# A change to a kernel

A Trainium2 kernel in raw Bass. Each change is traced through the code before it is run; then its result is given, and at the end why.

## The inputs

From the reference program:

~~~python
kernel_name = 'mk_adaln_d1_jaxref_r4_d2d41f'
~~~

The reference program's inputs, by name, type and shape:

~~~text
L0_attn_X: float32 [4, 512, 512]
L0_attn_W_in: float32 [512, 1536]
L0_attn_b_in: float32 [1536]
L0_attn_W_out: float32 [512, 512]
L0_attn_b_out: float32 [512]
L0_attn_gamma: float32 [512]
L0_attn_beta: float32 [512]
L0_ffn_W_up: float32 [512, 512]
L0_ffn_W_down: float32 [512, 512]
L0_ffn_W_gate: float32 [8, 512]
L0_ffn_W_expert: float32 [512, 512]
L0_c: float32 [4, 512]
L0_wmod: float32 [512, 3072]
~~~

## The kernel

This version passes the check below. Parts that the changes do not touch are left out, as marked.

~~~python
import concourse.bass as bass
from concourse import mybir
from contextlib import ExitStack
P = 128
B, S, D = 4, 512, 512
NT = S // P
NC = D // P
ROT = D // 4
NE = 8
NCOMP = 6
EPS = 1e-5
MIN_GATE = 0.25
IDENTITY_WEIGHT = 0.5
COL_GAMMA, COL_BETA, COL_BQ, COL_C, COL_WG = 0, NC, 2 * NC, 3 * NC, 3 * NC + NC * B
COLS = COL_WG + NC * NE
WK, WV, WQ, WO = range(4)
WUP, WEXP, WDOWN = WK, WV, WQ
KV_BANKS = ((0, 1), (2, 3))
Q_BANKS = (4, 5, 0, 1)
O_BANKS = (2, 3, 4, 5)
U_BANKS = (4, 5)
E_BANKS = (0, 1, 2, 3)
D_BANKS = (4, 5)
T_BANKS = (6, 7)
SMALL_BANK = 7
def build(nc, X, cols, ident, rot, w, wmod, brow, out):
    f32 = mybir.dt.float32
    f32r = mybir.dt.float32r
    ALU = mybir.AluOpType
    ACT = mybir.ActivationFunctionType
# ... lines 31 to 34 left out
    ROW_CA, ROW_SA, ROW_GA, ROW_GB = range(4)
    mod_rows = nc.dram_tensor("mod_rows", (4, B, D), f32, kind="Internal").ap()
    ctx = ExitStack()
    with ctx:
        def sb(name, shape, dt=f32):
            return ctx.enter_context(nc.sbuf_tensor(name, shape, dt))
        def sem(name):
            return ctx.enter_context(nc.semaphore(name))
        w_hi = sb("w_hi", [P, 4, NC, D], f32r)
        w_lo = sb("w_lo", [P, 4, NC, D], f32r)
# ... lines 45 to 67 left out
        gate_rows = tmp[0:B, 0:2]
        sign = kv[0:B, :, 1, :]
        gate_abs = tmp[0:B, 2:4]
# ... lines 71 to 107 left out
        ps = ctx.enter_context(nc.psum_tensor("ps", [P, 8, 512], f32))
# ... lines 109 to 113 left out
        sa_w = [sem(f"sa_w{k}") for k in range(NC)]
        wkv_in = [[sem(f"wkv_in{k}{i}") for i in range(2)] for k in range(NC)]
        w_in = [sem(f"w_in{i}") for i in range(7)]
        row_out = sem("row_out")
        ca_in = sem("ca_in")
        ga_in = sem("ga_in")
        gb_in = sem("gb_in")
        waits_done = sem("waits_done")
        cst = sem("cst")
        c_exp = sem("c_exp")
        c_steps = sem("c_steps")
        wg_hi_s = sem("wg_hi_s")
        mod_ps = sem("mod_ps")
        mod_sb = sem("mod_sb")
        whi_kv = sem("whi_kv")
        whi = sem("whi")
        wlo = sem("wlo")
        wlo_k, wlo_v = sem("wlo_k"), sem("wlo_v")
        ident_in = sem("ident_in")
        g2_s = sem("g2_s")
        gate_out = sem("gate_out")
        lg_t = sem("lg_t")
        lg_ps2 = sem("lg_ps2")
        bc_ps = sem("bc_ps")
        afold = sem("afold")
        xst_s, xmv_s, xve_s, xrs_s = (sem(n) for n in ("xst_s", "xmv_s", "xve_s", "xrs_s"))
        xnm_s = sem("xnm_s")
# ... lines 141 to 161 left out
        FREE_NSQ, FREE_RNM, FREE_ACC, FREE_O, FREE_DY = 4, 2, 1, NT, 4
        def wait(eng, s, v):
            if not (isinstance(v, int) and v <= 0):
                eng.wait_ge(s, v)
        def tok(b, t):
            return bass.ds((b * NT + t) * D, D)
        def x_slot(b):
            return xs[:, b * NT * D:(b + 1) * NT * D]
        def wait_apart(eng, s, v):
            eng.wait_ge(s, v)
            eng.sem_inc(waits_done, 1)
        N_CONST = 3 * 16
        W_ORDER = (WK, WV, WQ, WO, WUP, WEXP, WDOWN)
        w_raw = (stage[:, 0, :], stage[:, 1, :], x_slot(2), stage[:, 0, :], stage[:, 1, :], stage[:, 0, :], stage[:, 1, :])
        @block.sync
        def _(sp):
# ... lines 178 to 181 left out
            for k in range(NC):
                sp.dma_start(x_slot(3)[:, k * D:(k + 1) * D], wmod[0][:, k * D:(k + 1) * D]).then_inc(sa_w[k], 16)
            sp.dma_start(x_slot(1), wmod[2]).then_inc(wm_in[2], 16)
            sp.dma_start(gate_bc[:], wmod[4]).then_inc(wm_in[4], 16)
            sp.dma_start(idn[:], ident).then_inc(ident_in, 16)
            sp.wait_ge(mod_ps, 1)
            sp.dma_start(x_slot(2), wmod[5]).then_inc(wm_in[5], 16)
            sp.wait_ge(mod_ps, 2)
            sp.dma_start(x_slot(3), wmod[3]).then_inc(wm_in[3], 16)
            for k in range(NC):
                for i in range(2):
                    sp.dma_start(w_raw[i][:, k * D:(k + 1) * D], w[i][:, k * D:(k + 1) * D]).then_inc(wkv_in[k][i], 16)
            sp.wait_ge(mod_sb, 2)
            sp.dma_start(mod_rows[ROW_CA], rows[:, 0, :]).then_inc(row_out, 16)
            sp.dma_start(mod_rows[ROW_SA], rows[:, 1, :]).then_inc(row_out, 16)
            sp.dma_start(bkv_bc[:].rearrange("p a d -> p (a d)"), brow[0:1, 0:2 * D].to_broadcast([P, 2 * D])).then_inc(const_in, 16)
            sp.dma_start(rot_sb[:], rot).then_inc(const_in, 16)
            sp.dma_start(bo_bc[:], brow[0:1, 2 * D:3 * D].to_broadcast([P, D])).then_inc(const_in, 16)
            sp.wait_ge(mod_sb, 6)
            sp.dma_start(mod_rows[ROW_GA], gate_rows[:, 0, :]).then_inc(gate_out, 16)
            sp.dma_start(mod_rows[ROW_GB], gate_rows[:, 1, :]).then_inc(gate_out, 16)
            def load_x(b):
                sp.wait_ge(x_in, b * 16)
                sp.dma_start(x_slot(b).rearrange("p (t d) -> p t d", t=NT), x_batch[b]).then_inc(x_in, 16)
            def load_modulation(b):
                sp.wait_ge(h1_s, b * NT)
                sp.dma_start(ca_bc[:], mod_rows[ROW_CA, bass.ds(b, 1), :].to_broadcast([P, D])).then_inc(ca_in, 16)
                sp.dma_start(sa_bc[:], mod_rows[ROW_SA, bass.ds(b, 1), :].to_broadcast([P, D])).then_inc(ca_in, 16)
            load_x(1)
            sp.wait_ge(gate_out, 32)
            for b in range(B):
                sp.dma_start(gate_bc[:, b * D:(b + 1) * D],
                             mod_rows[ROW_GA, b:b + 1, :].to_broadcast([P, D])).then_inc(ga_in, 16)
            sp.wait_ge(mod_ps, 5)
            sp.dma_start(w_raw[2], w[2]).then_inc(w_in[2], 16)
            sp.wait_ge(wlo_k, NC)
            sp.dma_start(w_raw[3], w[3]).then_inc(w_in[3], 16)
            sp.wait_ge(row_out, 32)
            load_modulation(1)
            sp.wait_ge(wlo, 1)
            load_x(2)
            sp.wait_ge(mod_ps, 6)
            load_x(3)
            sp.wait_ge(wlo_v, NC)
            sp.dma_start(w_raw[4], w[4]).then_inc(w_in[4], 16)
            with sp.Fori(2, B) as b:
                load_modulation(b)
            sp.wait_ge(wlo, 2)
            sp.dma_start(w_raw[5], w[5]).then_inc(w_in[5], 16)
            sp.wait_ge(wlo, 3)
            sp.dma_start(w_raw[6], w[6]).then_inc(w_in[6], 16)
            sp.wait_ge(o_y, B * NT + FREE_O)
            for b in range(B):
                sp.dma_start(gate_bc[:, b * D:(b + 1) * D],
                             mod_rows[ROW_GB, b:b + 1, :].to_broadcast([P, D])).then_inc(gb_in, 16)
            with sp.Fori(0, B * NT) as i:
                sp.wait_ge(out_s, i + 1)
# ... lines 239 to 241 left out
        @block.gpsimd
        def _(pool):
            def power(dst, src, n, s):
                nc.gpsimd.tensor_tensor(dst, src, expo[:, 0:n], ALU.pow).then_inc(s, 1)
            def rstd_x(g):
                pool.wait_ge(xve_s, g + 1)
                power(xrs[:], xve[:], NT, xrs_s)
            def rstd_h(g, t0, n):
                pool.wait_ge(hve_s, g * NT + t0 + n)
                wait(pool, z_s, g * NT)
                nc.gpsimd.tensor_tensor(hrs[:, t0:t0 + n], hve[:, t0:t0 + n], expo[:, 0:n], ALU.pow).then_inc(hrs_s, n)
            def low_k(k):
                pool.wait_ge(whi_kv, 2 * k + 1)
                nc.gpsimd.tensor_tensor(w_lo[:, WK, k, :], w_raw[0][:, k * D:(k + 1) * D],
                                        w_hi[:, WK, k, :].bitcast(f32), ALU.subtract).then_inc(wlo_k, 1)
            def weight(b, t):
                pool.wait_ge(nsq_s, (b * NT + t) * 2 + 2 + FREE_NSQ)
                power(rnm[:, t % 2, :], nsq[:, t % 2, :], 2, rnm_s)
                pool.wait_ge(rnm_s, b * NT + t + 1 + FREE_RNM)
                nc.gpsimd.tensor_tensor(wgt[:, t % 2:t % 2 + 1], rnm[:, t % 2, 0:1], rnm[:, t % 2, 1:2],
                                        ALU.mult).then_inc(wgt_s, 1)
            def residual(g, t):
                base = (g * NT + t) * 3
                h = h1[:, t * D:(t + 1) * D]
                pool.wait_ge(z_s, g * NT + t + 1)
                nc.gpsimd.tensor_tensor(h, h, bo_bc[:], ALU.add).then_inc(r_s, 1)
                wait_apart(pool, r_s, base + 1)
                nc.gpsimd.tensor_tensor(h, h, gate_bc[:, bass.ds(g * D, D)], ALU.mult).then_inc(r_s, 1)
                wait_apart(pool, r_s, base + 2)
                nc.gpsimd.tensor_tensor(xs[:, tok(g, t)], xs[:, tok(g, t)], h, ALU.add).then_inc(r_s, 1)
            def attention_out(b, t):
                wait_apart(pool, o_y, b * NT + t + 1 + FREE_O)
                if t == 0:
                    wait_apart(pool, r_s, (b * NT + NT) * 3)
                nc.gpsimd.tensor_tensor(xs[:, tok(b, t)], xs[:, tok(b, t)], tmp[:, t, :], ALU.add).then_inc(x2_s, 1)
            def scale_rows(g, t):
                pool.wait_ge(xn_s, g * NT + t + 1)
                pool.wait_ge(r_s, ((g - 1) * NT + t + 1) * 3)
                if t == 0:
                    pool.wait_ge(ca_in, g * 32)
                nc.gpsimd.tensor_tensor(h1[:, t * D:(t + 1) * D], z[:, t, :], ca_bc[:], ALU.mult).then_inc(scaled_s, 1)
            def attention(b, last):
                weight(b, 0)
                residual(b, 1)
                weight(b, 1)
                residual(b, 2)
                rstd_h(b + 1, 0, NT) if last else rstd_x(b + 1)
                weight(b, 2)
                residual(b, 3)
                weight(b, 3)
                if not last:
                    for t in range(NT):
                        scale_rows(b + 1, t)
                    rstd_h(b + 1, 0, 2)
                    rstd_h(b + 1, 2, 2)
                    residual(b + 1, 0)
                for t in range(NT):
                    attention_out(b, t)
            pool.sem_inc(rnm_s, FREE_RNM)
            pool.wait_ge(cst, 4)
            rstd_x(0)
            rstd_h(0, 0, 2)
            rstd_h(0, 2, 2)
            for k in range(NC):
                low_k(k)
            pool.wait_ge(ga_in, B * 16)
            pool.wait_ge(const_in, N_CONST)
            residual(0, 0)
            with pool.Fori(0, B - 1) as b:
                attention(b, False)
            attention(B - 1, True)
            def ffn_out(b, t):
                n = b * NT + t
                wait_apart(pool, d_y, n * 2 + 2 + FREE_DY)
                nc.gpsimd.tensor_tensor(xs[:, tok(b, t)], xs[:, tok(b, t)], tmp[:, t, :], ALU.add).then_inc(out_s, 1)
            with pool.Fori(0, B - 1) as b:
# ... lines 318 to 323 left out
        def _(act):
            def split_hi(i):
                act.wait_ge(w_in[i], 16)
                if i == 4:
                    act.wait_ge(kv_ps, B * NT)
                if i == 6:
                    act.wait_ge(q_ps, B * NC)
                nc.scalar.activation(w_hi[:, W_ORDER[i]].rearrange("p k n -> p (k n)"), w_raw[i], ACT.Copy).then_inc(whi, 1)
            def norm_sums(b, t):
                act.wait_ge(kv_sb, b * NT + t + 1)
                act.wait_ge(rnm_s, b * NT + t - 1 + FREE_RNM)
                for i in range(2):
                    act.wait_ge(nsq_s, (b * NT + t) * 2 + i + FREE_NSQ)
                    nc.scalar.activation(sqj[:], kv[:, t % 2, i, :], ACT.Square,
                                         accum_out=nsq[:, t % 2, i:i + 1]).then_inc(nsq_s, 1)
            def split_hi_kv(k):
                for i in range(2):
                    act.wait_ge(wkv_in[k][i], 16)
                    nc.scalar.activation(w_hi[:, W_ORDER[i], k, :], w_raw[i][:, k * D:(k + 1) * D],
                                         ACT.Copy).then_inc(whi_kv, 1)
            def normalise_x(g, t0, n):
                act.wait_ge(xnm_s, g + 1)
                wait(act, t_ps, g * NC)
                for t in range(t0, t0 + n):
                    nc.scalar.activation(z[:, t, :], xs[:, tok(g, t)], ACT.Identity, bias=xnm[:, t:t + 1],
                                         scale=xrs[:, t:t + 1]).then_inc(xn_s, 1)
            def normalise(g, t0, n):
                act.wait_ge(hnm_s, g * NT + t0 + n)
                if t0 == 0:
                    wait(act, t_ps, g * NC)
                for t in range(t0, t0 + n):
                    src = h1[:, t * D:(t + 1) * D] if first_ln(g) else xs[:, tok(g_off(g), t)]
                    nc.scalar.activation(z[:, t, :], src, ACT.Identity, bias=hnm[:, t:t + 1],
                                         scale=hrs[:, t:t + 1]).then_inc(z_s, 1)
            def t_evac(g, c, ffn, after_q=False):
                n = g * NC + c
                act.wait_ge(t_ps, n + 1)
                if after_q and c < 2:
                    act.wait_ge(q_los, n - 1)
                else:
                    wait(act, t_los, n - 1)
                if ffn:
                    j = bass.ds((g - B) * NC + c, 1)
                    scale, bias = cb_col[:, j], sb_col[:, j]
                else:
                    scale, bias = col[:, COL_GAMMA + c:COL_GAMMA + c + 1], col[:, COL_BETA + c:COL_BETA + c + 1]
                nc.scalar.activation(full[:, c % 2, :], ps[:, T_BANKS[c % 2], :], ACT.Identity,
                                     bias=bias, scale=scale).then_inc(t_full, 1)
                act.wait_ge(t_full, n + 1)
                nc.scalar.activation(t_hi[:, c, :], full[:, c % 2, :], ACT.Copy).then_inc(t_his, 1)
            def q_evac(b, c):
                n = b * NC + c
                act.wait_ge(q_ps, n + 1)
                if c == 0:
                    act.wait_ge(ab_sb, b + 1)
                if c >= 2:
                    act.wait_ge(q_los, n - 1)
                else:
                    act.wait_ge(t_los, n + 3)
                nc.scalar.activation(full[:, c % 2, :], ps[:, Q_BANKS[c], :], ACT.Identity,
                                     bias=ab_col[:, c:c + 1], scale=a_col[:, c:c + 1]).then_inc(q_full, 1)
                act.wait_ge(q_full, n + 1)
                nc.scalar.activation(g_hi[:, c, :], full[:, c % 2, :], ACT.Copy).then_inc(q_his, 1)
            def u_evac(b, c):
                act.wait_ge(u_ps, b * NC + c + 1)
                nc.scalar.activation(g_hi[:, c, :], ps[:, U_BANKS[c % 2], :], ACT.Relu).then_inc(u_his, 1)
            def e_evac(b, t):
                act.wait_ge(e_ps, b * NT + t + 1)
                if t == 0:
                    act.wait_ge(rsum_s, b + 1)
                act.wait_ge(d_y, (b * NT + t - 2) * 2 + 1 + FREE_DY)
                nc.scalar.activation(es[:, t % 2, :], ps[:, E_BANKS[t], :], ACT.Copy,
                                     scale=rsum[:, t:t + 1]).then_inc(es_s, 1)
            def attention(b, last):
                for t in range(NT):
                    if isinstance(b, int) and b == 0 and t == 1:
                        split_hi(2)
                    norm_sums(b, t)
                    if t >= 2 and not last:
                        normalise_x(b + 1, t * 2 - 4, 2)
                if isinstance(b, int) and b == 0:
                    split_hi(3)
                state["first"] = not last
                if last:
                    split_hi(4)
                    split_hi(5)
                    normalise(b + 1, 0, NT)
                for c in range(NC):
                    q_evac(b, c)
                if not last:
                    normalise(b + 1, 0, 2)
                    normalise(b + 1, 2, 2)
                for c in range(NC):
                    if c == 0:
                        act.wait_ge(q_ps, b * NC + NC)
                    t_evac(b + 1, c, last, after_q=True)
            state = {"first": True}
            def first_ln(g):
                return state["first"]
            def g_off(g):
                return g - B
            act.sem_inc(nsq_s, FREE_NSQ)
            act.wait_ge(col_in, 16)
            nc.scalar.activation(sc_t[:, 0, :], col[:, COL_C:COL_C + NC * B], ACT.Exp, scale=-1.0).then_inc(c_exp, 1)
            nc.scalar.activation(wg_r[:, :, 0:NE], col[:, COL_WG:COLS].rearrange("p (k e) -> p k e", k=NC),
                                 ACT.Copy).then_inc(wg_hi_s, 1)
            normalise_x(0, 0, NT)
            normalise(0, 0, 2)
            normalise(0, 2, 2)
            split_hi_kv(0)
            for c in range(NC):
                t_evac(0, c, False)
                if c < NC - 1:
                    split_hi_kv(c + 1)
                if c == 0:
                    act.wait_ge(mod_ps, 5)
                    nc.scalar.activation(gate_rows, ps[0:B, 4:6, :], ACT.Copy, scale=2.0).then_inc(g2_s, 1)
            act.wait_ge(mod_sb, 7)
            attention(0, False)
            with act.Fori(1, B - 1) as b:
                attention(b, False)
            attention(B - 1, True)
            split_hi(6)
            def ffn(b, last):
                act.wait_ge(lg_ps, b + 1)
                nc.scalar.activation(lgt[:], ps[0:2 * NE, SMALL_BANK, :], ACT.Copy).then_inc(lg_t, 1)
                for c in range(NC):
                    u_evac(b, c)
                    if c == 1:
                        act.wait_ge(top_s, b * 5 + 5)
                        nc.scalar.activation(tex[:], tdif[:], ACT.Exp).then_inc(ex_s, 1)
                if not last:
                    normalise(b + B + 1, 0, NT)
                for c in range(NC):
                    if not last:
# ... lines 459 to 471 left out
        def _(dve):
            v = nc.vector
            def split_lo(i):
                dve.wait_ge(whi, i - 1)
                if i == 4:
                    dve.wait_ge(kv_ps, B * NT)
                r = W_ORDER[i]
                v.tensor_tensor(w_lo[:, r].rearrange("p k n -> p (k n)"), w_raw[i],
                                w_hi[:, r].rearrange("p k n -> p (k n)").bitcast(f32), ALU.subtract).then_inc(wlo, 1)
            def x_stats(g, t0, n):
                if t0 == 0:
                    dve.wait_ge(x_in, g * 16 + 16)
                for t in range(t0, t0 + n):
                    v.bn_stats(xst[:, t, :], xs[:, tok(g, t)]).then_inc(xst_s, 1)
            def x_aggr(g):
                for t in range(NT):
                    wait_apart(dve, xst_s, g * NT + t + 1)
                    v.bn_aggr(xmv[:, t, :], xst[:, t, :]).then_inc(xmv_s, 1)
                dve.wait_ge(xmv_s, g * NT + NT)
                v.tensor_scalar(xve[:], xmv[:, :, 1], EPS, None, ALU.add).then_inc(xve_s, 1)
            def x_shift(g):
                dve.wait_ge(xrs_s, g + 1)
                v.scalar_tensor_tensor(xnm[:], xmv[:, :, 0], -1.0, xrs[:], ALU.mult, ALU.mult).then_inc(xnm_s, 1)
            def h_row(g, t):
                n = g * NT + t
                h = h1[:, t * D:(t + 1) * D]
                if isinstance(g, int) and g == 0:
                    dve.wait_ge(scaled0_s, t + 1)
                    v.tensor_tensor(h, h, ps[:, 3, :], ALU.add).then_inc(h1_s, 1)
                else:
                    dve.wait_ge(scaled_s, n + 1 - NT)
                    v.tensor_tensor(h, h, sa_bc[:], ALU.add).then_inc(h1_s, 1)
            def h_stats(g, t):
                dve.wait_ge(h1_s, g * NT + t + 1)
                v.bn_stats(hst[:, t, :], h1[:, t * D:(t + 1) * D]).then_inc(hst_s, 1)
            def x2_rows(g, t):
                if t == 0:
                    wait_apart(dve, x2_s, (g - B + 1) * NT)
                v.bn_stats(hst[:, t, :], xs[:, tok(g - B, t)]).then_inc(hst_s, 1)
            def h_aggr(g, t0, n):
                for t in range(t0, t0 + n):
                    wait_apart(dve, hst_s, g * NT + t + 1)
                    v.bn_aggr(hmv[:, t, :], hst[:, t, :]).then_inc(hmv_s, 1)
                dve.wait_ge(hmv_s, g * NT + t0 + n)
                v.tensor_scalar(hve[:, t0:t0 + n], hmv[:, t0:t0 + n, 1], EPS, None, ALU.add).then_inc(hve_s, n)
            def h_shift(g, t0, n):
                dve.wait_ge(hrs_s, g * NT + t0 + n)
                v.scalar_tensor_tensor(hnm[:, t0:t0 + n], hmv[:, t0:t0 + n, 0], -1.0, hrs[:, t0:t0 + n],
                                       ALU.mult, ALU.mult).then_inc(hnm_s, n)
            def t_split(g, c):
                dve.wait_ge(t_his, g * NC + c + 1)
                v.tensor_tensor(t_lo[:, c, :], full[:, c % 2, :], t_hi[:, c, :].bitcast(f32),
                                ALU.subtract).then_inc(t_los, 1)
            def kv_rows(b, t):
                n = b * NT + t
                pair = KV_BANKS[t % 2]
                dve.wait_ge(kv_ps, n + 1)
                dve.wait_ge(nsq_s, (n - 1) * 2 + FREE_NSQ)
                v.tensor_tensor(kv[:, t % 2], ps[:, pair[0]:pair[0] + 2, :], bkv_bc[:], ALU.add).then_inc(kv_sb, 1)
            def kv_products(b, t):
                n = b * NT + t
                k, val = kv[:, t % 2, 0, :], kv[:, t % 2, 1, :]
                dve.wait_ge(kv_sb, n + 1)
                v.tensor_tensor(cross[:, 0:ROT], k[:, 0:ROT], val[:, ROT:2 * ROT], ALU.mult).then_inc(kcross, 1)
                v.tensor_tensor(cross[:, ROT:2 * ROT], k[:, ROT:2 * ROT], val[:, 0:ROT], ALU.mult).then_inc(kcross, 1)
                dve.wait_ge(kacc, n + FREE_ACC)
                v.tensor_tensor(prod[:, 0:D], k, val, ALU.mult).then_inc(kprod, 1)
                dve.wait_ge(kcross, n * 2 + 2)
                v.tensor_tensor(prod[:, D + ROT:D + 2 * ROT], cross[:, 0:ROT], cross[:, ROT:2 * ROT],
                                ALU.add).then_inc(krot, 1)
                dve.wait_ge(kprod, n + 1)
                v.tensor_tensor(prod[:, D:D + ROT], prod[:, 0:ROT], prod[:, ROT:2 * ROT], ALU.subtract).then_inc(krot, 1)
                dve.wait_ge(krot, n * 3 + 2)
                v.tensor_tensor(prod[:, D:D + 2 * ROT], prod[:, D:D + 2 * ROT], rot_sb[:, t, :],
                                ALU.mult).then_inc(krot, 1)
            def kv_sum(b, t):
                n = b * NT + t
                dve.wait_ge(krot, n * 3 + 3)
                dve.wait_ge(wgt_s, n + 1)
                if t == 0:
                    v.tensor_scalar(acc[:], prod[:], wgt[:, 0:1], None, ALU.mult).then_inc(kacc, 1)
                else:
                    dve.wait_ge(kacc, n + FREE_ACC)
                    v.scalar_tensor_tensor(acc[:], prod[:], wgt[:, t % 2:t % 2 + 1], acc[:],
                                           ALU.mult, ALU.add).then_inc(kacc, 1)
            def a_pairs(b):
                dve.wait_ge(kacc, b * NT + NT + FREE_ACC)
                blocks = acc[:].rearrange("p (g i r) -> p g i r", g=3, i=2)
                v.tensor_tensor(fold[:], blocks[:, 0:3:2, 0, :], blocks[:, 0:3:2, 1, :], ALU.add).then_inc(afold, 1)
                dve.wait_ge(afold, b * 3 + 1)
                v.tensor_tensor(pair[:, 0, :], fold[:, 0, :], fold[:, 1, :], ALU.add).then_inc(afold, 1)
                v.tensor_tensor(pair[:, 1, :], fold[:, 0, :], fold[:, 1, :], ALU.subtract).then_inc(afold, 1)
            def a_evac(b):
                dve.wait_ge(a_ps, b + 1)
                v.tensor_scalar(a_col[:], ps[:, SMALL_BANK, 0:NC], 1.0 - IDENTITY_WEIGHT, IDENTITY_WEIGHT,
                                ALU.mult, ALU.add).then_inc(a_sb, 1)
                dve.wait_ge(a_sb, b + 1)
                v.tensor_tensor(ab_col[:], a_col[:], col[:, COL_BQ:COL_BQ + NC], ALU.mult).then_inc(ab_sb, 1)
            def q_split(b, c):
                dve.wait_ge(q_his, b * NC + c + 1)
                v.tensor_tensor(g_lo[:, c, :], full[:, c % 2, :], g_hi[:, c, :].bitcast(f32),
                                ALU.subtract).then_inc(q_los, 1)
            def o_evac(b, t):
                n = b * NT + t
                dve.wait_ge(o_ps, n + 1)
                v.tensor_tensor(tmp[:, t, :], ps[:, O_BANKS[t], :], gate_bc[:, bass.ds(b * D, D)],
                                ALU.mult).then_inc(o_y, 1)
            def attention(b, last):
                for t in range(NT):
                    kv_rows(b, t)
                    if t > 0:
                        kv_sum(b, t - 1)
                    kv_products(b, t)
                    if t < 2 and not last:
                        x_stats(b + 1, 2 * t, 2)
                        if t == 1:
                            x_aggr(b + 1)
                    elif t == 0:
                        for j in range(NT):
                            x2_rows(B, j)
                        h_aggr(B, 0, NT)
                    elif t == 2 and not last:
                        x_shift(b + 1)
                    elif t == 1:
                        h_shift(B, 0, NT)
                    if isinstance(b, int) and b == 0 and t == 1:
                        split_lo(2)
                kv_sum(b, NT - 1)
                a_pairs(b)
                if isinstance(b, int) and b == 0:
                    split_lo(3)
                if last:
                    a_evac(b)
                    q_split(b, 0)
                    q_split(b, 1)
                    split_lo(4)
                    q_split(b, 2)
                    q_split(b, 3)
                    split_lo(5)
                else:
                    dve.wait_ge(ca_in, b * 32 + 32)
                    h_row(b + 1, 0)
                    h_row(b + 1, 1)
                    a_evac(b)
                    h_stats(b + 1, 0)
                    h_stats(b + 1, 1)
                    q_split(b, 0)
                    h_aggr(b + 1, 0, 2)
                    h_row(b + 1, 2)
                    q_split(b, 1)
                    h_shift(b + 1, 0, 2)
                    h_row(b + 1, 3)
                    h_stats(b + 1, 2)
                    q_split(b, 2)
                    h_stats(b + 1, 3)
                    h_aggr(b + 1, 2, 2)
                    q_split(b, 3)
                    h_shift(b + 1, 2, 2)
                for c in range(NC):
                    t_split(b + 1, c)
                for t in range(NT):
                    o_evac(b, t)
            def guard_gates(done):
                v.tensor_scalar(sign, gate_rows, 0.0, 0.5, ALU.is_ge, ALU.subtract).then_inc(mod_sb, 1)
                v.scalar_tensor_tensor(gate_abs, gate_rows, -1.0, gate_rows, ALU.mult, ALU.max).then_inc(mod_sb, 1)
                dve.wait_ge(mod_sb, done + 2)
                v.scalar_tensor_tensor(gate_rows, gate_abs, 2 * MIN_GATE, sign, ALU.max, ALU.mult).then_inc(mod_sb, 1)
            for s, n in ((kacc, FREE_ACC), (o_y, FREE_O), (d_y, FREE_DY)):
                dve.sem_inc(s, n)
            v.memset(half[:, 0:1], 1.0).then_inc(cst, 1)
            v.memset(half[:, 1:2], 0.5).then_inc(cst, 1)
            v.memset(ones[:], 1.0).then_inc(cst, 1)
            v.memset(expo[:], -0.5).then_inc(cst, 1)
            dve.wait_ge(c_exp, 1)
            v.tensor_scalar(sc_t[:, 1, :], sc_t[:, 0, :], 1.0, None, ALU.add).then_inc(c_steps, 1)
            dve.wait_ge(c_steps, 1)
            v.reciprocal(sc_t[:, 2, :], sc_t[:, 1, :]).then_inc(c_steps, 1)
            dve.wait_ge(c_steps, 2)
            v.tensor_tensor(sc[:], sc_t[:, 2, :], col[:, COL_C:COL_C + NC * B], ALU.mult).then_inc(c_steps, 1)
            dve.wait_ge(wg_hi_s, 1)
            v.tensor_tensor(wg_r[:, :, NE:2 * NE], col[:, COL_WG:COLS].rearrange("p (k e) -> p k e", k=NC),
                            wg_r[:, :, 0:NE].bitcast(f32), ALU.subtract).then_inc(c_steps, 1)
            x_stats(0, 0, NT)
            x_aggr(0)
            dve.wait_ge(mod_ps, 1)
            v.tensor_scalar(rows[:, 0, :], ps[0:B, 0, :], 1.0, None, ALU.add).then_inc(mod_sb, 1)
            x_shift(0)
            dve.wait_ge(mod_ps, 2)
            v.tensor_copy(rows[:, 1, :], ps[0:B, 1, :]).then_inc(mod_sb, 1)
            def scale_row0(t):
                dve.wait_ge(bc_ps, 1)
                dve.wait_ge(xn_s, t + 1)
                v.tensor_tensor(h1[:, t * D:(t + 1) * D], z[:, t, :], ps[:, 2, :], ALU.mult).then_inc(scaled0_s, 1)
            scale_row0(0)
            scale_row0(1)
# ... lines 667 to 670 left out
            h_stats(0, 1)
            h_aggr(0, 0, 2)
            scale_row0(2)
            scale_row0(3)
            h_shift(0, 0, 2)
            h_row(0, 2)
            h_row(0, 3)
            h_stats(0, 2)
            h_stats(0, 3)
            h_aggr(0, 2, 2)
            dve.wait_ge(mod_ps, 4)
            v.tensor_scalar(cb_col[:].rearrange("p (b c) -> p c b", c=NC),
                            ps[:, 0, 0:NC * B].rearrange("p (c b) -> p c b", c=NC), 1.0, None, ALU.add).then_inc(mod_sb, 1)
            h_shift(0, 2, 2)
            for c in range(NC):
                if c == 1:
                    dve.wait_ge(g2_s, 1)
                    guard_gates(3)
                dve.wait_ge(whi_kv, 2 * c + 2)
                v.tensor_tensor(w_lo[:, WV, c, :], w_raw[1][:, c * D:(c + 1) * D],
                                w_hi[:, WV, c, :].bitcast(f32), ALU.subtract).then_inc(wlo_v, 1)
                t_split(0, c)
            dve.wait_ge(mod_ps, 6)
            v.tensor_copy(sb_col[:].rearrange("p (b c) -> p c b", c=NC),
                          ps[:, 1, 0:NC * B].rearrange("p (c b) -> p c b", c=NC)).then_inc(mod_sb, 1)
            dve.wait_ge(const_in, N_CONST)
            dve.wait_ge(row_out, 32)
            attention(0, False)
            with dve.Fori(1, B - 1) as b:
                attention(b, False)
            attention(B - 1, True)
            split_lo(6)
            def routing(b):
                dve.wait_ge(lg_ps2, b + 1)
                v.tensor_copy(lg2[:], ps[:, SMALL_BANK, 0:NT * 2 * NE].rearrange("p (t e) -> p t e", t=NT)).then_inc(lg_s, 1)
                dve.wait_ge(lg_s, b * 2 + 1)
                v.tensor_tensor(lg[:], lg2[:, :, 0:NE], lg2[:, :, NE:2 * NE], ALU.add).then_inc(lg_s, 1)
                wait_apart(dve, lg_s, b * 2 + 2)
                for t in range(NT):
                    v.max(top8[:, t, :], lg[:, t, :]).then_inc(top_s, 1)
                dve.wait_ge(top_s, b * 5 + 4)
                v.tensor_tensor(tdif[:], top8[:, :, 0:2], top8[:, :, 0:1].to_broadcast([P, NT, 2]),
                                ALU.subtract).then_inc(top_s, 1)
            def routing_sum(b):
                dve.wait_ge(ex_s, b + 1)
                v.tensor_tensor(tsum[:], tex[:, :, 0], tex[:, :, 1], ALU.add).then_inc(lg_sum, 1)
                dve.wait_ge(lg_sum, b * 3 + 1)
                v.reciprocal(trec[:], tsum[:]).then_inc(lg_sum, 1)
                dve.wait_ge(lg_sum, b * 3 + 2)
                v.tensor_tensor(trw[:], tex[:], trec[:].rearrange("p (t o) -> p t o", o=1).to_broadcast([P, NT, 2]),
                                ALU.mult).then_inc(lg_sum, 1)
                dve.wait_ge(lg_sum, b * 3 + 3)
                v.tensor_tensor(rsum[:], trw[:, :, 0], trw[:, :, 1], ALU.add).then_inc(rsum_s, 1)
            def u_split(b, c):
                dve.wait_ge(u_his, b * NC + c + 1)
                v.scalar_tensor_tensor(g_lo[:, c, :], ps[:, U_BANKS[c % 2], :], 0.0, g_hi[:, c, :].bitcast(f32),
                                       ALU.max, ALU.subtract).then_inc(u_los, 1)
            def d_evac(b, t, last):
                n = b * NT + t
                y = tmp[:, t, :]
                dve.wait_ge(d_ps, n + 1)
                dve.wait_ge(es_s, n + 1)
                if last:
                    dve.wait_ge(out_s, n - 3)
                v.tensor_tensor(y, ps[:, D_BANKS[t % 2], :], es[:, t % 2, :], ALU.add).then_inc(d_y, 1)
                dve.wait_ge(d_y, n * 2 + 1 + FREE_DY)
                v.tensor_tensor(y, y, gate_bc[:, bass.ds(b * D, D)], ALU.mult).then_inc(d_y, 1)
            def ffn(b, last):
                for c in range(NC):
# ... lines 740 to 762 left out
        def _(pe):
            mm = nc.tensor.matmul
            def three(dst, l_hi, l_lo, r_hi, r_lo, start, stop):
                mm(dst, l_hi, r_hi, start=start, stop=False)
                mm(dst, l_hi, r_lo, start=False, stop=False)
                return mm(dst, l_lo, r_hi, start=False, stop=stop)
            def mod_row(bank, src, sems):
                for k in range(NC):
                    pe.wait_ge(sems[k % len(sems)], 16)
                    last = mm(ps[0:B, bank, :], sc[:, k * B:(k + 1) * B], src[:, k * D:(k + 1) * D],
                              start=(k == 0), stop=(k == NC - 1))
                last.then_inc(mod_ps, 1)
            def mod_col(bank, src, s):
                pe.wait_ge(s, 16)
                for c in range(NC):
                    for k in range(NC):
                        last = mm(ps[:, bank, c * B:(c + 1) * B], src[:, k * D + c * P:k * D + (c + 1) * P],
                                  sc[:, k * B:(k + 1) * B], start=(k == 0), stop=(k == NC - 1))
                last.then_inc(mod_ps, 1)
            def transposes(g, c):
                if c == 0:
                    pe.wait_ge(z_s, g * NT + NT)
                wait(pe, t_full, g * NC + c - 1)
                for t in range(NT):
                    last = nc.tensor.transpose(ps[:, T_BANKS[c % 2], t * P:(t + 1) * P], z[:, t, c * P:(c + 1) * P], idn[:])
                last.then_inc(t_ps, 1)
# ... lines 789 to 803 left out
            def feature_chunk(bank, r, c, s):
                for k in range(NC):
                    last = three(ps[:, bank, :], w_hi[:, r, k, c * P:(c + 1) * P], w_lo[:, r, k, c * P:(c + 1) * P],
                                 t_hi[:, k, :], t_lo[:, k, :], k == 0, k == NC - 1)
                last.then_inc(s, 1)
            def a_sums(b):
                pe.wait_ge(afold, b * 3 + 3)
                a = ps[:, SMALL_BANK, :]
                mm(a[:, 0:1], pair[:, 0, :], half[:, 1:2], start=True, stop=True)
                mm(a[:, 1:2], pair[:, 1, :], half[:, 1:2], start=True, stop=True)
                mm(a[:, 2:3], acc[:, 2 * P:3 * P], half[:, 0:1], start=True, stop=True)
                mm(a[:, 3:4], acc[:, 3 * P:4 * P], half[:, 0:1], start=True, stop=True).then_inc(a_ps, 1)
            def attention(b, last):
                for t in range(NT):
                    kv_tile(b, t)
                for c in range(NC):
                    if c == 2:
                        pe.wait_ge(kv_sb, b * NT + 3)
                    if c == 3:
                        a_sums(b)
                    if c == 0:
                        pe.wait_ge(wlo, 1)
                        pe.wait_ge(t_los, b * NC + NC)
                        pe.wait_ge(o_y, b * NT + FREE_O)
                    feature_chunk(Q_BANKS[c], WQ, c, q_ps)
                for c in range(NC):
                    pe.wait_ge(q_los, b * NC + c + 1)
                    for t in range(NT):
                        if c == 0 and t == 0:
                            pe.wait_ge(kv_sb, b * NT + NT)
                            pe.wait_ge(wlo, 2)
                        if c == 0 and t == 3:
                            pe.wait_ge(q_los, b * NC + 2)
                        done = three(ps[:, O_BANKS[t], :], g_hi[:, c, t * P:(t + 1) * P], g_lo[:, c, t * P:(t + 1) * P],
                                     w_hi[:, WO, c, :], w_lo[:, WO, c, :], c == 0, c == NC - 1)
                        if c == NC - 1:
                            done.then_inc(o_ps, 1)
                    if last:
                        if c == 0:
                            transposes(b + 1, 0)
                        if c < NC - 1:
                            transposes(b + 1, c + 1)
                    elif c == 2:
                        transposes(b + 1, 0)
                        transposes(b + 1, 1)
                    elif c == 3:
                        transposes(b + 1, 2)
                        transposes(b + 1, 3)
# ... lines 852 to 854 left out
            for i in range(2):
                pe.wait_ge(mod_sb, i + 1)
                mm(ps[:, 2 + i, :], ones[:], rows[0:1, i, :], start=True, stop=True).then_inc(bc_ps, 1)
            mod_row(4, x_slot(1), wm_in[2:3])
            mod_col(0, gate_bc[:], wm_in[4])
            mod_row(5, x_slot(2), wm_in[5:6])
            pe.wait_ge(ident_in, 16)
            transposes(0, 0)
            transposes(0, 1)
            mod_col(1, x_slot(3), wm_in[3])
            transposes(0, 2)
            transposes(0, 3)
            pe.wait_ge(mod_sb, 7)
            with pe.Fori(0, B - 1) as b:
                attention(b, False)
            attention(B - 1, True)
            def ffn(b, last):
                pe.wait_ge(t_los, (b + B) * NC + NC)
                for k in range(NC):
                    mm(ps[0:2 * NE, SMALL_BANK, :], wg_r[:, k, :], t_hi[:, k, :], start=(k == 0), stop=False)
                    done = mm(ps[0:NE, SMALL_BANK, :], wg_r[:, k, 0:NE], t_lo[:, k, :], start=False, stop=(k == NC - 1))
                done.then_inc(lg_ps, 1)
                pe.wait_ge(wlo, 3)
                for c in range(NC):
                    if c < 2:
                        pe.wait_ge(o_y, B * NT - 1 + c + FREE_O)
                        pe.wait_ge(d_y, (b * NT + c - 2) * 2 + 1 + FREE_DY)
                    else:
                        pe.wait_ge(u_los, b * NC + c - 1)
                    feature_chunk(U_BANKS[c % 2], WUP, c, u_ps)
                    if c == 0:
                        wait_apart(pe, lg_t, b + 1)
                        for t in range(NT):
                            done = nc.tensor.transpose(ps[:, SMALL_BANK, t * 2 * NE:(t + 1) * 2 * NE],
                                                       lgt[:, t * P:(t + 1) * P], idn[0:2 * NE, 0:2 * NE])
                        done.then_inc(lg_ps2, 1)
                pe.wait_ge(wlo, 4)
                for t in range(NT):
                    for k in range(NC):
                        done = three(ps[:, E_BANKS[t], :], t_hi[:, k, t * P:(t + 1) * P], t_lo[:, k, t * P:(t + 1) * P],
                                     w_hi[:, WEXP, k, :], w_lo[:, WEXP, k, :], k == 0, k == NC - 1)
                    done.then_inc(e_ps, 1)
                if not last:
                    pe.wait_ge(lg_s, b * 2 + 1)
                    transposes(b + B + 1, 0)
                    transposes(b + B + 1, 1)
                for t in range(NT):
# ... lines 902 to 906 left out
                    for k in range(NC):
                        done = three(ps[:, D_BANKS[t % 2], :], g_hi[:, k, t * P:(t + 1) * P], g_lo[:, k, t * P:(t + 1) * P],
                                     w_hi[:, WDOWN, k, :], w_lo[:, WDOWN, k, :], k == 0, k == NC - 1)
                    done.then_inc(d_ps, 1)
                    if t == 0 and not last:
                        transposes(b + B + 1, 2)
# ... lines 913 to 921 left out
    def chunks(m):
        return np.ascontiguousarray(m.reshape(NC, P, -1).transpose(1, 0, 2).reshape(P, -1))
    w_in = a["L0_attn_W_in"].reshape(D, 3, D)[:, :, perm]
# ... lines 925 to 943 left out
def kernel(**inputs):
    import numpy as np
    import concourse.bacc as bacc
    from concourse.bass_utils import run_bass_kernel_spmd
    arrays = layout(inputs)
    nc = bacc.Bacc("TRN2", target_bir_lowering=False, num_devices=1, dynamic_dma_scratch_size=1024)
    args = {k: nc.dram_tensor(f"in_{k}", v.shape, mybir.dt.from_np(v.dtype), kind="ExternalInput").ap()
            for k, v in arrays.items()}
    out = nc.dram_tensor("out_0", (B, S, D), mybir.dt.float32, kind="ExternalOutput").ap()
    build(nc, **args, out=out)
    r = run_bass_kernel_spmd(nc, [{f"in_{k}": v for k, v in arrays.items()}], core_ids=[0])
    return r.results[0]["out_0"]
~~~

## The check

Each version is built for the chip and then run in the instruction-level simulator with its race detector on. The run must end, and the outputs must be finite and agree with the reference within bounds. A version can fail by a data race, a semaphore race, a deadlock, NaN or inf, wrong values, a read of memory that it has not written, or a refusal by the build. The simulator fills memory that was never written with NaN and refuses most reads of bytes that still belong to an earlier tile.

## Change 1, to the kernel above

~~~diff
--- before.py
+++ after.py
@@ -125,7 +125,7 @@
         wg_hi_s = sem("wg_hi_s")
         mod_ps = sem("mod_ps")
         mod_sb = sem("mod_sb")
-        whi_kv = sem("whi_kv")
+        whi_k, whi_v = sem("whi_k"), sem("whi_v")
         whi = sem("whi")
         wlo = sem("wlo")
         wlo_k, wlo_v = sem("wlo_k"), sem("wlo_v")
@@ -191,15 +191,17 @@
             for k in range(NC):
                 for i in range(2):
                     sp.dma_start(w_raw[i][:, k * D:(k + 1) * D], w[i][:, k * D:(k + 1) * D]).then_inc(wkv_in[k][i], 16)
+            sp.wait_ge(mod_ps, 5)
+            sp.dma_start(w_raw[2], w[2]).then_inc(w_in[2], 16)
             sp.wait_ge(mod_sb, 2)
             sp.dma_start(mod_rows[ROW_CA], rows[:, 0, :]).then_inc(row_out, 16)
             sp.dma_start(mod_rows[ROW_SA], rows[:, 1, :]).then_inc(row_out, 16)
+            sp.wait_ge(mod_sb, 5)
+            sp.dma_start(mod_rows[ROW_GA], gate_rows[:, 0, :]).then_inc(gate_out, 16)
+            sp.dma_start(mod_rows[ROW_GB], gate_rows[:, 1, :]).then_inc(gate_out, 16)
             sp.dma_start(bkv_bc[:].rearrange("p a d -> p (a d)"), brow[0:1, 0:2 * D].to_broadcast([P, 2 * D])).then_inc(const_in, 16)
             sp.dma_start(rot_sb[:], rot).then_inc(const_in, 16)
             sp.dma_start(bo_bc[:], brow[0:1, 2 * D:3 * D].to_broadcast([P, D])).then_inc(const_in, 16)
-            sp.wait_ge(mod_sb, 6)
-            sp.dma_start(mod_rows[ROW_GA], gate_rows[:, 0, :]).then_inc(gate_out, 16)
-            sp.dma_start(mod_rows[ROW_GB], gate_rows[:, 1, :]).then_inc(gate_out, 16)
             def load_x(b):
                 sp.wait_ge(x_in, b * 16)
                 sp.dma_start(x_slot(b).rearrange("p (t d) -> p t d", t=NT), x_batch[b]).then_inc(x_in, 16)
@@ -207,13 +209,11 @@
                 sp.wait_ge(h1_s, b * NT)
                 sp.dma_start(ca_bc[:], mod_rows[ROW_CA, bass.ds(b, 1), :].to_broadcast([P, D])).then_inc(ca_in, 16)
                 sp.dma_start(sa_bc[:], mod_rows[ROW_SA, bass.ds(b, 1), :].to_broadcast([P, D])).then_inc(ca_in, 16)
-            load_x(1)
             sp.wait_ge(gate_out, 32)
             for b in range(B):
                 sp.dma_start(gate_bc[:, b * D:(b + 1) * D],
                              mod_rows[ROW_GA, b:b + 1, :].to_broadcast([P, D])).then_inc(ga_in, 16)
-            sp.wait_ge(mod_ps, 5)
-            sp.dma_start(w_raw[2], w[2]).then_inc(w_in[2], 16)
+            load_x(1)
             sp.wait_ge(wlo_k, NC)
             sp.dma_start(w_raw[3], w[3]).then_inc(w_in[3], 16)
             sp.wait_ge(row_out, 32)
@@ -251,7 +251,7 @@
                 wait(pool, z_s, g * NT)
                 nc.gpsimd.tensor_tensor(hrs[:, t0:t0 + n], hve[:, t0:t0 + n], expo[:, 0:n], ALU.pow).then_inc(hrs_s, n)
             def low_k(k):
-                pool.wait_ge(whi_kv, 2 * k + 1)
+                pool.wait_ge(whi_k, k + 1)
                 nc.gpsimd.tensor_tensor(w_lo[:, WK, k, :], w_raw[0][:, k * D:(k + 1) * D],
                                         w_hi[:, WK, k, :].bitcast(f32), ALU.subtract).then_inc(wlo_k, 1)
             def weight(b, t):
@@ -336,11 +336,9 @@
                     act.wait_ge(nsq_s, (b * NT + t) * 2 + i + FREE_NSQ)
                     nc.scalar.activation(sqj[:], kv[:, t % 2, i, :], ACT.Square,
                                          accum_out=nsq[:, t % 2, i:i + 1]).then_inc(nsq_s, 1)
-            def split_hi_kv(k):
-                for i in range(2):
-                    act.wait_ge(wkv_in[k][i], 16)
-                    nc.scalar.activation(w_hi[:, W_ORDER[i], k, :], w_raw[i][:, k * D:(k + 1) * D],
-                                         ACT.Copy).then_inc(whi_kv, 1)
+            def split_hi_k(k):
+                act.wait_ge(wkv_in[k][0], 16)
+                nc.scalar.activation(w_hi[:, WK, k, :], w_raw[0][:, k * D:(k + 1) * D], ACT.Copy).then_inc(whi_k, 1)
             def normalise_x(g, t0, n):
                 act.wait_ge(xnm_s, g + 1)
                 wait(act, t_ps, g * NC)
@@ -395,19 +393,19 @@
                 nc.scalar.activation(es[:, t % 2, :], ps[:, E_BANKS[t], :], ACT.Copy,
                                      scale=rsum[:, t:t + 1]).then_inc(es_s, 1)
             def attention(b, last):
-                for t in range(NT):
-                    if isinstance(b, int) and b == 0 and t == 1:
-                        split_hi(2)
+                state["first"] = not last
+                for t in range(NT):
+                    if isinstance(b, int) and b == 0 and t == 2:
+                        split_hi(3)
                     norm_sums(b, t)
-                    if t >= 2 and not last:
-                        normalise_x(b + 1, t * 2 - 4, 2)
-                if isinstance(b, int) and b == 0:
-                    split_hi(3)
-                state["first"] = not last
+                    if t >= 2:
+                        if last:
+                            normalise(b + 1, t * 2 - 4, 2)
+                        else:
+                            normalise_x(b + 1, t * 2 - 4, 2)
                 if last:
                     split_hi(4)
                     split_hi(5)
-                    normalise(b + 1, 0, NT)
                 for c in range(NC):
                     q_evac(b, c)
                 if not last:
@@ -430,15 +428,13 @@
             normalise_x(0, 0, NT)
             normalise(0, 0, 2)
             normalise(0, 2, 2)
-            split_hi_kv(0)
+            act.wait_ge(mod_ps, 5)
+            nc.scalar.activation(gate_abs, ps[0:B, 4:6, :], ACT.Abs, scale=2.0).then_inc(g2_s, 1)
             for c in range(NC):
+                split_hi_k(c)
                 t_evac(0, c, False)
-                if c < NC - 1:
-                    split_hi_kv(c + 1)
-                if c == 0:
-                    act.wait_ge(mod_ps, 5)
-                    nc.scalar.activation(gate_rows, ps[0:B, 4:6, :], ACT.Copy, scale=2.0).then_inc(g2_s, 1)
-            act.wait_ge(mod_sb, 7)
+            split_hi(2)
+            act.wait_ge(mod_sb, 6)
             attention(0, False)
             with act.Fori(1, B - 1) as b:
                 attention(b, False)
@@ -586,20 +582,19 @@
                         x_stats(b + 1, 2 * t, 2)
                         if t == 1:
                             x_aggr(b + 1)
-                    elif t == 0:
-                        for j in range(NT):
-                            x2_rows(B, j)
-                        h_aggr(B, 0, NT)
-                    elif t == 2 and not last:
+                    elif t < 2:
+                        x2_rows(B, 2 * t)
+                        x2_rows(B, 2 * t + 1)
+                        if t == 1:
+                            h_aggr(B, 0, NT)
+                    elif t == 2 and last:
+                        h_shift(B, 0, NT)
+                    elif t == 2:
                         x_shift(b + 1)
-                    elif t == 1:
-                        h_shift(B, 0, NT)
-                    if isinstance(b, int) and b == 0 and t == 1:
-                        split_lo(2)
+                    if isinstance(b, int) and b == 0 and t == 2:
+                        split_lo(3)
                 kv_sum(b, NT - 1)
                 a_pairs(b)
-                if isinstance(b, int) and b == 0:
-                    split_lo(3)
                 if last:
                     a_evac(b)
                     q_split(b, 0)
@@ -631,11 +626,6 @@
                     t_split(b + 1, c)
                 for t in range(NT):
                     o_evac(b, t)
-            def guard_gates(done):
-                v.tensor_scalar(sign, gate_rows, 0.0, 0.5, ALU.is_ge, ALU.subtract).then_inc(mod_sb, 1)
-                v.scalar_tensor_tensor(gate_abs, gate_rows, -1.0, gate_rows, ALU.mult, ALU.max).then_inc(mod_sb, 1)
-                dve.wait_ge(mod_sb, done + 2)
-                v.scalar_tensor_tensor(gate_rows, gate_abs, 2 * MIN_GATE, sign, ALU.max, ALU.mult).then_inc(mod_sb, 1)
             for s, n in ((kacc, FREE_ACC), (o_y, FREE_O), (d_y, FREE_DY)):
                 dve.sem_inc(s, n)
             v.memset(half[:, 0:1], 1.0).then_inc(cst, 1)
@@ -682,17 +672,25 @@
             v.tensor_scalar(cb_col[:].rearrange("p (b c) -> p c b", c=NC),
                             ps[:, 0, 0:NC * B].rearrange("p (c b) -> p c b", c=NC), 1.0, None, ALU.add).then_inc(mod_sb, 1)
             h_shift(0, 2, 2)
-            for c in range(NC):
-                if c == 1:
-                    dve.wait_ge(g2_s, 1)
-                    guard_gates(3)
-                dve.wait_ge(whi_kv, 2 * c + 2)
-                v.tensor_tensor(w_lo[:, WV, c, :], w_raw[1][:, c * D:(c + 1) * D],
-                                w_hi[:, WV, c, :].bitcast(f32), ALU.subtract).then_inc(wlo_v, 1)
-                t_split(0, c)
+            def split_v(k):
+                raw, hi = w_raw[1][:, k * D:(k + 1) * D], w_hi[:, WV, k, :]
+                dve.wait_ge(wkv_in[k][1], 16)
+                v.tensor_copy(hi, raw).then_inc(whi_v, 1)
+                dve.wait_ge(whi_v, k + 1)
+                v.tensor_tensor(w_lo[:, WV, k, :], raw, hi.bitcast(f32), ALU.subtract).then_inc(wlo_v, 1)
+            split_v(0)
+            dve.wait_ge(g2_s, 1)
+            v.tensor_scalar(sign, ps[0:B, 4:6, :], 0.0, 0.5, ALU.is_ge, ALU.subtract).then_inc(mod_sb, 1)
+            dve.wait_ge(mod_sb, 4)
+            v.scalar_tensor_tensor(gate_rows, gate_abs, 2 * MIN_GATE, sign, ALU.max, ALU.mult).then_inc(mod_sb, 1)
+            t_split(0, 0)
             dve.wait_ge(mod_ps, 6)
             v.tensor_copy(sb_col[:].rearrange("p (b c) -> p c b", c=NC),
                           ps[:, 1, 0:NC * B].rearrange("p (c b) -> p c b", c=NC)).then_inc(mod_sb, 1)
+            for c in range(1, NC):
+                split_v(c)
+                t_split(0, c)
+            split_lo(2)
             dve.wait_ge(const_in, N_CONST)
             dve.wait_ge(row_out, 32)
             attention(0, False)
@@ -864,7 +862,7 @@
             mod_col(1, x_slot(3), wm_in[3])
             transposes(0, 2)
             transposes(0, 3)
-            pe.wait_ge(mod_sb, 7)
+            pe.wait_ge(mod_sb, 6)
             with pe.Fori(0, B - 1) as b:
                 attention(b, False)
             attention(B - 1, True)
~~~

### Trace

1. The hunks, in order:
   - `whi_kv` becomes `whi_k` and `whi_v`.
   - SP: `w[2]` (into x_slot(2)) moves up behind `mod_ps` 5. The gate stores wait on `mod_sb` 5 and precede the three constants. `load_x(1)` moves behind the gate broadcasts.
   - Pool: `low_k` waits `whi_k`.
   - ACT: `split_hi_k` handles only WK. In attention, `split_hi(3)` moves to t=2, and for the last batch `normalise(B)` moves into t=2,3. The prologue gets `ACT.Abs` into `gate_abs`, then `split_hi(2)`, then a `mod_sb` 6 wait.
   - DVE: x2_rows/h_aggr/h_shift are spread over t=0..2, and `split_lo(3)` runs at t=2. `guard_gates` becomes a sign read from PSUM banks 4,5 plus one combine. `split_v` is new. `split_lo(2)` precedes attention.
   - PE: waits `mod_sb` 6.

2. Does each `mod_sb` threshold match its event? In DVE order: rows 0 gives 1, rows 1 gives 2, `cb_col` 3, `sign` 4, `gate_rows` 5, `sb_col` 6. SP's wait for 5 is the final gate rows. The wait for 6 by ACT and PE is the last increment. The DVE's own wait for 4 precedes the read of `sign`. One engine makes all increments, and its queue is strict FIFO. The renumbering agrees.

3. `mod_ps` counts: two rows in the omitted lines give 1 and 2, as the waits on 1 and 2 imply. `mod_row(4)` gives 3, `mod_col(0)` 4, `mod_row(5)` 5, `mod_col(1)` 6. SP now overwrites x_slot(2) with w[2] after 5, which is the end of `mod_row(5, x_slot(2))`. x_slot(1) (count 3) and gate_bc (count 4) are also finished before their reloads. x_slot(3) still waits for 6.

4. Gate arithmetic. Before: gate = 2g, sign = ±0.5 by gate>=0, result max(|2g|, 0.5)*sign. Now `gate_abs` = Abs(2.0*g), and sign comes from g itself. A positive factor leaves the comparison alone, so the result is identical. Shapes: ps[0:4, 4:6, :] is [4,2,512], like kv[0:4,:,1,:] and tmp[0:4,2:4]. Abs sits in every table set by the Trainium skill's ScalarE page, and ACT may read PSUM. The DVE instruction has one PSUM tensor.

5. Could ACT and DVE meet in banks 4,5? ACT's Abs waits `mod_ps` 5. The DVE waits `g2_s` 1, raised on completion of Abs, before reading the banks. That wait also orders the `gate_abs` write before the combine. PE next writes banks 4,5 in attention, behind `mod_sb` 6. The transposes in between use 6,7 and `mod_col(1)` uses bank 1. No overlap remains.

6. kv and tmp reuse: `kv_rows(0,0)` overwrites `sign`. It waits `kv_ps` 1, which PE produces only after `mod_sb` 6, past the combine at 5. tmp is rewritten by `o_evac(0,0)`, after `h_row(1)` has waited `ca_in` 32. SP issues those DMAs only after `gate_out` 32, so the DMA reads of gate_rows have finished.

7. WV split. `split_v(k)` waits `wkv_in[k][1]` 16, copies to `w_hi[:, WV, k]`, waits `whi_v` k+1, then subtracts. For k=0: copy gives 1, wait 1, `wlo_v` 1. For k=3: copy gives 4, wait 4, `wlo_v` 4. The output is f32r from the DVE, as `w_lo` already is. The subtraction takes whatever hi was written, so hi+lo follows raw. stage[:,1] is reloaded after `wlo_v` 4, behind both DVE reads, and ACT no longer reads it.

8. WK: `split_hi_k(k)` raises `whi_k` k+1, Pool waits for k+1, then `wlo_k`. The stage[:,0] reload waits for `wlo_k` 4, which implies ACT's reads too. What `kv_tile` waits on is left out; `wlo_k` and `wlo_v` still carry the same meaning, each behind its hi part.

9. Can the prologue hang? SP at `mod_ps` 5 needs wm_in[5] and earlier, all issued before. SP at `mod_sb` 5 needs ACT's Abs (after z rows and `mod_ps` 5) and `split_v(0)`, whose DMA is already issued. DVE: `t_split(0,0)` needs `t_his` 1, then `mod_ps` 6. PE reaches 6 after transposes(0,0) and (0,1), whose `t_full` waits are -1 and 0, so no t_split is needed. transposes(0,2) needs `t_full` 1 from `t_evac(0,0)`. `t_evac(0,2)` waits `t_los` 1 and `t_evac(0,3)` waits 2, both given by earlier `t_split`s. ACT's `split_hi(2)` needs w_in[2], issued before SP's `mod_sb` waits. `split_lo(2)` waits `whi` 1. No cycle appears.

10. Batch 0 with weight 3. SP issues w[3] after gate_out, ga DMAs, `load_x(1)` (x_in 16) and `wlo_k` 4. Pool produces `wlo_k` before it waits `ga_in`. ACT at t=2 waits w_in[3], then raises `whi` 2. DVE at t=2: `kv_rows(0,2)` needs nsq_s 6 (norm_sums(0,0)), and `kv_sum(0,1)` needs wgt 2, from nsq 8, both before `split_hi(3)`. `x_shift(1)` needs Pool's `rstd_x(1)`, placed before weight(0,2). Then `split_lo(3)` waits `whi` 2 and raises `wlo` 2, which PE needs only in the output product. `normalise_x(1,0,2)` needs `x_shift(1)`, issued before `split_lo(3)`. It closes.

11. Does the last batch deadlock, with Pool's `rstd_h(4)` sitting between residual(3,2) and weight(3,2)? It waits hve_s 20, from DVE `h_aggr(4)` at t=1, which depends on x2_s 4 and wgt 13 only. DVE t=2: `kv_sum(3,1)` needs weight(3,1), before rstd_h. Then `h_shift` waits hrs_s 20 and raises hnm_s from 16 to 20. ACT t=2 waits 18, after norm_sums(3,2), whose `rnm_s` wait of 15 is weight(3,0). At t=3 it waits 20, already met. norm_sums(3,3) needs kv_rows(3,3), which needs norm_sums(3,1). Everything advances.

12. Early writes of z. `normalise(4,0,2)` waits t_ps 16, all transposes of group 3 done; the second half follows on the same queue. `state["first"]` is False before these calls in the last batch, so the source is xs of batch 0, complete by x2_s 4 through the DVE chain. The hnm reader of group 3 finished before z_s 16, which Pool waited for before writing hrs. `x2_rows(B,0)` carries the wait for rows 1 to 3.

13. Wait removal: the old `whi_kv` 2c+2 is replaced by the DMA wait plus `whi_v`. Constants load later, but both users wait `const_in` 48. `load_x(2)` is gated by `wlo` 1, whose chain covers both reads of x_slot(2).

14. The riskiest new access is DVE reading banks 4,5 for `sign` beside ACT's Abs; `dve.wait_ge(g2_s, 1)` closes it. Residual doubt lies in the omitted `kv_tile` lines and in how the DVE copy rounds to f32r. The forecast is a pass.

Verdict before the run: it passes the check (chance of passing: 86 in 100).

### Result

The version passed the check.

## Why change 1 passed

A near version failed with a data race:

~~~text
PsumBankConflict: PSUM bank conflict (core 0): Activation READ(ps) and the earlier DVE READ(ps) both use PSUM bank 4, partitions 0-31, and nothing orders them: the earlier instruction is DVE instruction #44 and engine Activation is only synchronized with DVE instructions through #41.
Prior Instruction I-1203 : DVE TensorScalarPtr wait:S[mod_ps]>=5 out=[dt.float32@kv_set+512:[[2048, 4], [1024, 2], [1, 512]]] in=[dt.float32@ps_set+2048:[[4096, 4], [1, 1024]], 0, 0.5] op0=AluOpType.is_ge reverse0=False op1=AluOpType.subtract reverse1=False apply_transpose=False is_tensor_scalar_addr=False is_scalar_tensor_tensor=False is_tensor_tensor_scan=False negate_second_output=False  update:S[mod_sb]++1
[cut]
~~~

From that version to this one:

~~~diff
--- before.py
+++ after.py
@@ -680,7 +680,6 @@
                 v.tensor_tensor(w_lo[:, WV, k, :], raw, hi.bitcast(f32), ALU.subtract).then_inc(wlo_v, 1)
             split_v(0)
-            dve.wait_ge(mod_ps, 5)
+            dve.wait_ge(g2_s, 1)
             v.tensor_scalar(sign, ps[0:B, 4:6, :], 0.0, 0.5, ALU.is_ge, ALU.subtract).then_inc(mod_sb, 1)
-            dve.wait_ge(g2_s, 1)
             dve.wait_ge(mod_sb, 4)
             v.scalar_tensor_tensor(gate_rows, gate_abs, 2 * MIN_GATE, sign, ALU.max, ALU.mult).then_inc(mod_sb, 1)
~~~

The easiest place to break was the gate guard. Before the change only ACT read PSUM banks 4 and 5, into `gate_rows`, and the DVE worked from SBUF. Now both engines read `ps[0:B, 4:6, :]`: ACT for `gate_abs`, the DVE for `sign`. `dve.wait_ge(g2_s, 1)` stands before the `sign` read. Since `g2_s` is raised by the Abs activation, that read starts only after ACT has left the banks. The same wait orders the `gate_abs` write before the combine.

The near version had `dve.wait_ge(mod_ps, 5)` in that place and `g2_s` only after `sign`. ACT's Abs waits for `mod_ps` 5 as well, so nothing separated the two reads. The message shows exactly this: the DVE TensorScalarPtr with `wait:S[mod_ps]>=5` and `is_ge`/`subtract`, against an Activation read of bank 4, partitions 0-31, with "nothing orders them". The rule comes from the message, and the Trainium skill's PSUM page agrees: two engines on one bank and quadrant collide, reads against reads included.

The data dependency alone would have allowed the late wait, because `sign` does not use `gate_abs`. The bank rule does not. The renumbered `mod_sb` thresholds also fit: `sign` 4, `gate_rows` 5, `sb_col` 6.

The trace in hindsight. The forecast was right. Step 5 decided it: it asked whether ACT and DVE could meet in banks 4 and 5 and closed that with `g2_s`; step 14 named the same access as the riskiest.

One step overstates. Step 11 says that `h_aggr(4)` depends on x2_s 4 and wgt 13 only, but on the DVE queue it also stands behind `kv_rows(3,1)`, which waits for `kv_ps` 14 and `nsq_s` 28; the PE and the previous batch's `norm_sums` supply these, so its conclusion stands. The other steps are not contradicted by the printed code. The recounted values hold: `mod_sb` 4, 5 and 6, `hve_s` 20, `hnm_s` 18 and 20, the `rnm_s` wait of 15, and `nsq_s` 6 and 8.

Step 3 took the first two `mod_ps` increments from waits, since their lines are left out. Step 8 could not see the waits in `kv_tile`. The pass settles the doubts of step 14 about `kv_tile` and the DVE copy to f32r for the simulator and its bounds only; the chip is not run.

To carry over. When a change makes a second engine read a PSUM result directly, check that a wait on the first reader's completion stands before the second read, even where neither read depends on the other's data; a shared wait on the producing matmul does not separate them.
